# Shared rows for the softmax maxima of a head group, and a regrouped order of score, exponential and value steps

A Trainium2 kernel in raw Bass, reviewed for correctness before it was run.

## The reference

~~~python
import numpy as np
import jax
import jax.numpy as jnp
def _softmax(x, axis=-1):
    return jax.nn.softmax(x, axis=axis)
def _gelu(x):
    return jax.nn.gelu(x, approximate=True)
def _silu(x):
    return jax.nn.silu(x)
def _sigmoid(x):
    return jax.nn.sigmoid(x)
def _layernorm(x, axis=-1, eps=1e-05):
    m = jnp.mean(x, axis=axis, keepdims=True)
    v = jnp.var(x, axis=axis, keepdims=True)
    return (x - m) / jnp.sqrt(v + eps)
def _scatter_add(tgt, idx, src, axis=0):
    return tgt.at[idx].add(src)
def _segment_sum(src, seg, n):
    return jax.ops.segment_sum(src, seg, n)
kernel_name = 'mk_prb_d1_jaxref_r8_7c9216'
def setup_inputs(seed: int=0):
    np.random.seed(seed)
    _w = jnp.asarray
    def _L0_attn_setup():
        import jax, jax.numpy as jnp
        import numpy as np
        B, S, E, H = (2, 256, 256, 16)
        D = E // H
        ROPE_BASE = 10000.0
        def rotate_half(x):
            x1 = x[..., ::2]
            x2 = x[..., 1::2]
            return jnp.stack((-x2, x1), axis=-1).reshape(x.shape[:-1] + (x.shape[-1],))
        def rope_cos_sin(seq_len, head_dim, start_pos=0):
            inv_freq = 1.0 / ROPE_BASE ** (jnp.arange(0, head_dim, 2, dtype=jnp.float32) / head_dim)
            positions = jnp.arange(start_pos, start_pos + seq_len, dtype=jnp.float32)
            freqs = jnp.outer(positions, inv_freq)
            emb = jnp.concatenate([freqs, freqs], axis=-1)
            return (emb[None, None].astype(jnp.float32), emb)
        key = jax.random.key(seed)
        k1, k2, k3 = jax.random.split(key, 3)
        x = jax.random.normal(k1, (B, S, E), dtype=jnp.float32)
        Wqkv = jax.random.normal(k2, (3 * E, E), dtype=jnp.float32) * E ** (-0.5)
        Wout = jax.random.normal(k3, (E, E), dtype=jnp.float32) * E ** (-0.5)
        return {'x': x, 'Wqkv': Wqkv, 'Wout': Wout}
    _L0_attn_in = _L0_attn_setup()
    def _L0_ffn_setup():
        import jax, jax.numpy as jnp
        import numpy as np
        B, S, DIM = (4, 64, 256)
        E, INTER = (32, 128)
        G, TOPK_G, TOPK = (8, 4, 6)
        ROUTE_SCALE = 2.5
        SHARED_INTER = 2 * INTER
        def _gate(xf, gate_w):
            scores = jax.nn.sigmoid(xf @ gate_w.T)
            gs = scores.reshape(-1, G, E // G)
            group_scores = gs.max(axis=-1)
            _, gidx = jax.lax.top_k(group_scores, TOPK_G)
            gmask = jnp.any(jnp.arange(G)[None, None, :] == gidx[:, :, None], axis=1)
            masked = jnp.where(gmask[:, :, None], gs, -jnp.inf).reshape(-1, E)
            _, idx = jax.lax.top_k(masked, TOPK)
            w = jnp.take_along_axis(scores, idx, axis=1)
            w = w / jnp.sum(w, axis=-1, keepdims=True) * ROUTE_SCALE
            return (w, idx)
        key = jax.random.key(seed)
        ks = jax.random.split(key, 8)
        sd = 0.02
        return {'x': jax.random.normal(ks[0], (B, S, DIM), jnp.float32), 'gate_w': jax.random.normal(ks[1], (E, DIM), jnp.float32) * sd, 'w11': jax.random.normal(ks[2], (E, INTER, DIM), jnp.float32) * sd, 'w33': jax.random.normal(ks[3], (E, INTER, DIM), jnp.float32) * sd, 'w22': jax.random.normal(ks[4], (E, DIM, INTER), jnp.float32) * sd, 'sw1': jax.random.normal(ks[5], (SHARED_INTER, DIM), jnp.float32) * sd, 'sw2': jax.random.normal(ks[6], (DIM, SHARED_INTER), jnp.float32) * sd, 'sw3': jax.random.normal(ks[7], (SHARED_INTER, DIM), jnp.float32) * sd}
    _L0_ffn_in = _L0_ffn_setup()
    _d = {'L0_attn_x': _L0_attn_in['x'], 'L0_attn_Wqkv': _L0_attn_in['Wqkv'], 'L0_attn_Wout': _L0_attn_in['Wout'], 'L0_ffn_gate_w': _L0_ffn_in['gate_w'], 'L0_ffn_w11': _L0_ffn_in['w11'], 'L0_ffn_w33': _L0_ffn_in['w33'], 'L0_ffn_w22': _L0_ffn_in['w22'], 'L0_ffn_sw1': _L0_ffn_in['sw1'], 'L0_ffn_sw2': _L0_ffn_in['sw2'], 'L0_ffn_sw3': _L0_ffn_in['sw3']}
    _x0 = _d['L0_attn_x']
    _d['L0_attn_x'] = jax.random.normal(jax.random.fold_in(jax.random.key(seed), 1), (1, 2048, 256), dtype=_x0.dtype)
    del _x0
    return _d
def reference(L0_attn_x, L0_attn_Wqkv, L0_attn_Wout, L0_ffn_gate_w, L0_ffn_w11, L0_ffn_w33, L0_ffn_w22, L0_ffn_sw1, L0_ffn_sw2, L0_ffn_sw3):
    def _L0_attn_ref(x, Wqkv, Wout):
        import jax, jax.numpy as jnp
        import numpy as np
        B, S, E, H = (2, 256, 256, 16)
        D = E // H
        ROPE_BASE = 10000.0
        def rotate_half(x):
            x1 = x[..., ::2]
            x2 = x[..., 1::2]
            return jnp.stack((-x2, x1), axis=-1).reshape(x.shape[:-1] + (x.shape[-1],))
        def rope_cos_sin(seq_len, head_dim, start_pos=0):
            inv_freq = 1.0 / ROPE_BASE ** (jnp.arange(0, head_dim, 2, dtype=jnp.float32) / head_dim)
            positions = jnp.arange(start_pos, start_pos + seq_len, dtype=jnp.float32)
            freqs = jnp.outer(positions, inv_freq)
            emb = jnp.concatenate([freqs, freqs], axis=-1)
            return (emb[None, None].astype(jnp.float32), emb)
        batch, seq_len, emb = x.shape
        scale = D ** (-0.5)
        qkv = x @ Wqkv.T
        qkv = qkv.reshape(batch, seq_len, 3, H, D)
        qkv = jnp.transpose(qkv, (2, 0, 3, 1, 4))
        q, k, v = (qkv[0], qkv[1], qkv[2])
        inv_freq = 1.0 / ROPE_BASE ** (jnp.arange(0, D, 2, dtype=jnp.float32) / D)
        positions = jnp.arange(seq_len, dtype=jnp.float32)
        freqs = jnp.outer(positions, inv_freq)
        emb_ang = jnp.concatenate([freqs, freqs], axis=-1)
        cos = jnp.cos(emb_ang)[None, None]
        sin = jnp.sin(emb_ang)[None, None]
        q = q * cos + rotate_half(q) * sin
        k = k * cos + rotate_half(k) * sin
        scores = jnp.einsum('bhqd,bhkd->bhqk', q, k) * scale
        causal = jnp.arange(seq_len)[None, :] > jnp.arange(seq_len)[:, None]
        scores = jnp.where(causal[None, None], -jnp.inf, scores)
        attn = jax.nn.softmax(scores, axis=-1)
        out = jnp.einsum('bhqk,bhkd->bhqd', attn, v)
        out = jnp.transpose(out, (0, 2, 1, 3)).reshape(batch, seq_len, emb)
        return out @ Wout.T
    def _L0_ffn_ref(x, gate_w, w11, w33, w22, sw1, sw2, sw3):
        import jax, jax.numpy as jnp
        import numpy as np
        B, S, DIM = (4, 64, 256)
        E, INTER = (32, 128)
        G, TOPK_G, TOPK = (8, 4, 6)
        ROUTE_SCALE = 2.5
        SHARED_INTER = 2 * INTER
        def _gate(xf, gate_w):
            scores = jax.nn.sigmoid(xf @ gate_w.T)
            gs = scores.reshape(-1, G, E // G)
            group_scores = gs.max(axis=-1)
            _, gidx = jax.lax.top_k(group_scores, TOPK_G)
            gmask = jnp.any(jnp.arange(G)[None, None, :] == gidx[:, :, None], axis=1)
            masked = jnp.where(gmask[:, :, None], gs, -jnp.inf).reshape(-1, E)
            _, idx = jax.lax.top_k(masked, TOPK)
            w = jnp.take_along_axis(scores, idx, axis=1)
            w = w / jnp.sum(w, axis=-1, keepdims=True) * ROUTE_SCALE
            return (w, idx)
        xf = x.reshape(-1, DIM)
        T = xf.shape[0]
        w, idx = _gate(xf, gate_w)
        c = jnp.zeros((T, E), xf.dtype).at[jnp.arange(T)[:, None], idx].add(w)
        g = jnp.einsum('td,eid->tei', xf, w11)
        u = jnp.einsum('td,eid->tei', xf, w33)
        act = jax.nn.silu(g) * u
        y = jnp.einsum('tei,te,edi->td', act, c, w22)
        shared = jax.nn.silu(xf @ sw1.T) * (xf @ sw3.T) @ sw2.T
        return (y + shared).reshape(x.shape)
    x = L0_attn_x
    xn = _layernorm(x, axis=-1)
    x = x + _L0_attn_ref(xn, L0_attn_Wqkv, L0_attn_Wout) + _L0_ffn_ref(xn, L0_ffn_gate_w, L0_ffn_w11, L0_ffn_w33, L0_ffn_w22, L0_ffn_sw1, L0_ffn_sw2, L0_ffn_sw3)
    return x
_drawn_inputs = setup_inputs
def setup_inputs(seed=0):
    import zlib
    import numpy as np
    out = dict(_drawn_inputs(seed))
    spreads = {}
    factors = {'L0_ffn_gate_w': 5.798,
     'L0_ffn_w11': 5.267,
     'L0_ffn_w33': 5.205,
     'L0_ffn_w22': 5.219,
     'L0_ffn_sw1': 3.82,
     'L0_ffn_sw2': 3.806,
     'L0_ffn_sw3': 3.792}
    for name, (base, spread) in spreads.items():
        noise = np.random.default_rng([zlib.crc32(name.encode()), seed]).standard_normal(out[name].shape)
        drawn = base * np.exp(spread * noise) if base else spread * noise
        out[name] = jnp.asarray(drawn.astype(out[name].dtype))
    for name, factor in factors.items():
        out[name] = (out[name] * factor).astype(out[name].dtype)
    return out
~~~

## The kernel before

This version passed the check below.

Parts that the change does not touch are left out, as marked.

~~~python
from contextlib import ExitStack
import numpy as np
import concourse.bass as bass
from concourse import mybir
ALU = mybir.AluOpType
ACT = mybir.ActivationFunctionType
AX = mybir.AxisListType
F32 = mybir.dt.float32
BF16 = mybir.dt.bfloat16
I32 = mybir.dt.int32
U32 = mybir.dt.uint32
F16 = mybir.dt.float16
P = 128
T = 2048
NT = T // P
D = 256
DC = D // P
H = 16
DH = D // H
HG = 4
NG = H // HG
GW = HG * DH
E = 32
INTER = 128
G = 8
EG = E // G
TOPK_G = 4
TOPK = 6
ROUTE_SCALE = 2.5
EPS = 1e-5
SLOT_TILES = T * TOPK // P + E
SLOTS = SLOT_TILES * P
ATTN_SCALE = DH ** -0.5
TERMS = 6
KQ = TERMS * DH
KM = KQ + 3
CH = 512
NCH = T // CH
TPC = CH // P
QT4 = NT // 4
NB = 4
FT = 4
XR = 8
HOT = 4
XW = D + E
AHEAD = 4
TOKENS_FROM, TOKENS_TO = 8, 50
EXPERTS_AT = (1, NCH - 1)
PROJECT_FROM = 146
VW = 32
MASKED = -1e30
SATURATED = 16.6355
GONE = -1e30
SENTINEL = 1e38
PICKED = 2e38
C_QK, C_V, C_G, C_U, C_L = 0, 2 * D, 3 * D, 4 * D, 5 * D
C_END = C_L + E
EARLY, LATE = slice(0, QT4), slice(QT4, NT)
MIDDLE, LAST = slice(QT4, 2 * QT4), slice(2 * QT4, NT)
SPLIT = 3
SLOT_TERM = ((0, 0, 1, 1, 0, 2), (0, 1, 0, 1, 2, 0))
COLS = 2 * D // P
STORES = 2 * TERMS * 2
ROUTE_PIECES, SLOT_PIECES = 13, 14
def strips(g, c):
    return [("mx", g, c, t, j, p) for t in range(TPC * c, TPC * c + TPC) for j in range(HG // 2) for p in range(c + 1)]
def projections(tiles):
    order = [("oT", tiles[0])]
    for t in tiles:
        if t + 1 in tiles:
            order.append(("oT", t + 1))
        order.append(("oM", t))
    return order
def due(goals, at):
    upto = 0
    for (a0, n0), (a1, n1) in zip(goals, goals[1:]):
        if at > a0:
            upto = n0 + -(-(n1 - n0) * (min(at, a1) - a0) // (a1 - a0))
    return upto
def whole_order():
    key_blocks = [(g, c, kb) for g in range(NG) for c in range(NCH) for kb in range(TPC * (c + 1))]
    scores, score_goals = [], [(0, 0)]
    for c in range(1, NCH):
        scores += strips(0, c)
        score_goals.append((4 * (key_blocks.index((0, c, 0)) - 1), len(scores)))
    score_goals[-1] = (4 * (key_blocks.index((0, NCH - 1, 0)) - 1), len(scores))
    for g in range(1, NG):
        for c in range(NCH):
            scores += strips(g, c)
        score_goals.append((4 * (key_blocks.index((g, NCH - 1, 0)) - 2), len(scores)))
    tokens = [("tok", u) for u in range(NT // 2)]
    token_goals = [(0, 0), (4 * TOKENS_FROM, 0), (4 * TOKENS_TO, len(tokens))]
    ready = NT - TPC
    ends = projections(range(ready))
    end_goals = [(0, 0), (4 * PROJECT_FROM, 0), (4 * (len(key_blocks) - 1), len(ends))]
    chain = [("route", i) for i in range(ROUTE_PIECES)]
    chain += [("counts",), ("slots", 0), ("ranks",)] + [("slots", i) for i in range(1, 7)]
    chain += [("owner",)] + [("slots", i) for i in range(7, SLOT_PIECES)]
    order = []
    for step in strips(0, 0):
        order += [step, chain.pop(0)]
    opening = len(order)
    order += [("mc", 0, 0), ("mt", 0, 0)]
    fills = [[scores, score_goals, 0], [tokens, token_goals, 0], [ends, end_goals, 0]]
    later = []
    at = 0
    def some(everything=False):
        nonlocal at
        at += 1
        for fill in fills:
            steps, goals, done = fill
            upto = len(steps) if everything else max(done, due(goals, at))
            for step in steps[done:upto]:
                order.append(step)
                if step[0] == "mx" and step == strips(step[1], step[2])[-1]:
                    order.append(("mc", *step[1:3]))
                    later.append((at + 4, ("mt", *step[1:3])))
            fill[2] = upto
        for _ in range(2):
            if chain:
                order.append(chain.pop(0))
        for when, step in [x for x in later if x[0] <= at]:
            order.append(step)
            later.remove((when, step))
    def values(pending):
        order.append(("pv", *pending))
        if pending[2] == TPC * (pending[1] + 1) - 1:
            order.append(("oe", *pending[:2]))
            later.append((at + 4, ("ot", *pending[:2])))
            if pending[1] == NCH - 1:
                order.append(("v4", pending[0] + 1))
    pending = []
    for g, c, kb in key_blocks:
        if (g, c, kb) == (*EXPERTS_AT, 0):
            for block in pending:
                values(block)
            pending = []
            before = len(order)
            order.append(later.pop()[1])
        order.append(("st", g, c, kb, 0))
        some()
        order.append(("st", g, c, kb, 1))
        some()
        if len(pending) == 2:
            values(pending.pop(0))
        order.append(("st", g, c, kb, 2))
        some()
        order.append(("st", g, c, kb, 3))
        some()
        pending.append((g, c, kb))
    some(True)
    assert not later and not chain
    order += [("pv", *block) for block in pending] + [("oe", *pending[-1][:2]), ("ot", *pending[-1][:2])]
    return order[:opening], order[opening:before], order[before:] + projections(range(ready, NT))
def places(order, belongs):
    return {step: n for n, step in enumerate(step for step in order if belongs(step))}
def banks_in_turn(order):
    bank_of, last_in, free, n = {}, {}, [4, 5], 0
    for step in order:
        if step == ("slots", SLOT_PIECES - 1):
            free.insert(0, 7)
        elif for_scalar(step):
            b = free.pop(0)
            free.append(b)
            bank_of[step] = (b, last_in.get(b))
            last_in[b] = n
# ... lines 167 to 174 left out
def layer(nc, x, wqkvT, sw1T, sw3T, gateT, sw2T, woutT, wexp, cos, sin, out):
    xn_dram = nc.dram_tensor("normed_rows", [T, XW], F32, kind="Internal").ap()
    term_rows = nc.dram_tensor("term_rows", [2, H, TERMS, DH, T], BF16, kind="Internal").ap()
    yg_dram = nc.dram_tensor("expert_rows", [SLOTS, D], F32, kind="Internal").ap()
    opening, early, late = whole_order()
    order = opening + early + late
    A_AT, D_AT = places(order, for_scalar), places(order, for_vector)
    A_BANK = banks_in_turn(order)
    PV_AT = places(order, lambda step: step[0] == "pv")
    OE_AT = places(order, lambda step: step[0] == "oe")
    MC_AT = places(order, lambda step: step[0] == "mc")
    with ExitStack() as ctx:
        def sb(name, shape, dt=F32):
            return ctx.enter_context(nc.sbuf_tensor(name, shape, dt))
        def sem(name):
            return ctx.enter_context(nc.semaphore(name))
        d_ring = [ctx.enter_context(nc.psum_tensor(f"vector_banks{i}", [P, 2, 512], F32)) for i in range(2)]
        bank = [d_ring[0][:, 0, :], d_ring[0][:, 1, :], d_ring[1][:, 0, :], d_ring[1][:, 1, :]]
        bank += [ctx.enter_context(nc.psum_tensor(f"bank{i}", [P, 512], F32)) for i in range(4, 8)]
# ... lines 194 to 212 left out
        QW = HG * T // 2
        EARLY_WORDS = 15360
# ... lines 215 to 262 left out
        row_i = routing([P, P], I32)
        count_from_0 = counting([P, P], F16)
        count_from_1 = counting([P, P], F16)
        token_i = routing([P, NT], I32)
        token = counting([P, NT])
        hi_i = routing([P, NT, TOPK], U32)
        hi = counting([P, NT, TOPK])
        lo1 = counting([P, NT, TOPK])
        wgt = routing([P, NT, E])
        wsum = sb("wsum", [P, NT])
        triu = sb("triu", [P, P], BF16)
        onesb = sb("onesb", [P, P], BF16)
        ones_e = routing([P, E])
        cnt = routing([P, E], I32)
        pad = routing([P, E])
        ends = sb("ends", [P, E])
        tile_at = sb("tile_at", [P, 1])
        tile_i = sb("tile_i", [P, 1], I32)
        owner = sb("owner", [P, 1])
        owner_cmp = routing([P, E])
        owner_row = sb("owner_row", [1, P], I32)
        ends_row = sb("ends_row", [1, E], I32)
        slot = sb("slot", [P, NT, 8])
        slot_i = sb("slot_i", [P, NT, TOPK], U32)
        tok_i = sb("tok_i", [P, SLOT_TILES], U32)
        slot_w = sb("slot_w", [P, SLOT_TILES])
        tok_sum = sb("tok_sum", [P, SLOT_TILES])
        QK = turned[:, :].bitcast(BF16)
        def q_turned(rows, j, q0, w):
            return QK[rows, j * T + q0:j * T + q0 + w]
        def k_turned(par, rows, j, k0, w):
            at = (1 + par) * HG * T + j * T + k0
            return QK[rows, at:at + w]
# ... lines 296 to 300 left out
        PT = [half[:, i * 2 * CH:(i + 1) * 2 * CH].rearrange("p (h q) -> p h q", q=CH)
# ... lines 302 to 320 left out
        OVER_Y = (0, 1)
# ... lines 322 to 337 left out
        def _(sp):
            def load_x(tiles, arrived):
                sp.dma_start(res[:, tiles, :], x[tiles.start * P:tiles.stop * P, :].rearrange("(t p) d -> p t d", p=P)
                             ).then_inc(s[arrived], 16)
            load_x(EARLY, "x_in")
            for dst, src, width in ((C_QK, wqkvT, 3 * D), (C_G, sw1T, D), (C_U, sw3T, D), (C_L, gateT, E)):
                sp.dma_start(wcat[:, :, dst:dst + width],
                             src.rearrange("(c p) n -> p c n", p=P)).then_inc(s["w_in"], 16)
            load_x(MIDDLE, "middle_in")
            load_x(LAST, "last_in")
            sp.dma_start(cos_sb[:, :, :], cos.rearrange("(t p) n -> p t n", p=P)).then_inc(s["tables_in"], 16)
            sp.dma_start(sin_sb[:, :, :], sin.rearrange("(t p) n -> p t n", p=P)).then_inc(s["tables_in"], 16)
            sp.dma_start(sw2[:, :, :], sw2T.rearrange("(c p) n -> p c n", p=P)).then_inc(s["w2_in"], 16)
            sp.dma_start(wout[:, :, :], woutT.rearrange("(c p) n -> p c n", p=P)).then_inc(s["w2_in"], 16)
            sp.wait_ge(s["ident_made"], 1)
            sp.dma_start(QK[KQ:KM, HG * T:2 * HG * T].rearrange("p (a n) -> p a n", n=P),
                         onesb[0:KM - KQ, :].unsqueeze(1).to_broadcast([KM - KQ, HG * T // P, P])).then_inc(s["ones_made"], 16)
            def load_terms(kind, g, c):
                at, arrived = (0, q_in[c]) if kind == 0 else ((1 + parity(g)) * HG * T, k_in[parity(g)][c])
                sp.dma_start(QK[0:KQ, at:at + HG * T].rearrange("p (h q) -> p h q", q=T)[:, :, c * CH:(c + 1) * CH],
                             term_rows[kind, g * HG:(g + 1) * HG, :, :, c * CH:(c + 1) * CH].rearrange("h s d t -> (s d) h t")
                             ).then_inc(arrived, 16)
            def store_weights(quarter):
                sp.wait_ge(s["routed"], quarter + 1)
                rows = xn_dram[quarter * QT4 * P:(quarter + 1) * QT4 * P, :].rearrange("(t p) d -> p t d", p=P)
                sp.dma_start(rows[:, :, D:XW], wgt[:, quarter * QT4:(quarter + 1) * QT4, :]).then_inc(s["weights_stored"], 16)
            def used(g, c):
                sp.wait_ge(s["scalar_bank_full"], A_AT["st", g, c, TPC * (c + 1) - 1, HG - 1] + 1)
            for quarter in range(4):
                sp.wait_ge(s["xn_ready"], QT4 * (quarter + 1))
# ... lines 368 to 372 left out
                for kind in range(2):
                    for place, n in enumerate(SLOT_TERM[kind]):
                        for half in range(2):
                            sp.dma_start(term_rows[kind, half * H // 2:(half + 1) * H // 2, place, :, quarter * CH:(quarter + 1) * CH],
                                         staged[quarter % 2][:, n, 2 * kind + half, :]).then_inc(s["terms_stored"], 16)
                sp.wait_ge(s["terms_stored"], 16 * STORES * (quarter + 1))
                for kind in range(2):
                    load_terms(kind, 0, quarter)
            def load(e, b, first=False):
                if not first:
                    end = sp.value_load(ends_row[0:1, bass.ds(e - NB, 1)], min_val=1, max_val=SLOT_TILES + 1)
                if not first or b:
                    sp.wait_ge(s["weights_in"], 16 * e)
                if not first:
                    sp.wait_ge(s["y_done"], end)
                    e = sp.snap(e, min_val=0, max_val=E - 1)
                sp.dma_start(wt[:, b, :], wexp[bass.ds(e, 1), :, :].rearrange("e p n -> (e p) n")).then_inc(s["weights_in"], 16)
            sp.wait_ge(s["shared_added"], NT)
            for c in range(NCH):
                load_terms(1, 1, c)
            sp.wait_ge(s["ones_made"], 16)
            sp.dma_start(QK[KQ:KM, 2 * HG * T:3 * HG * T], QK[KQ:KM, HG * T:2 * HG * T]).then_inc(s["ones_in"], 16)
            store_weights(3)
            sp.wait_ge(s["plan_ready"], 1)
            sp.wait_ge(s["xn_stored"], 16 * 4)
            for b in range(NB):
                load(b, b, True)
            for c in range(NCH):
                used(0, c)
                load_terms(0, 1, c)
            for c in range(NCH):
                load_terms(1, 2, c)
            for c in range(NCH - 1):
# ... lines 406 to 418 left out
                sp.wait_ge(s["vector_bank_read"], D_AT["oM", t] + 1)
                sp.dma_start(out[t * P:(t + 1) * P, :], res[:, t, :]).then_inc(s["written"], 16)
            sp.wait_ge(s["written"], 16 * NT)
        @block.gpsimd
        def _(gp):
            gp.memset(V4[:, :, :, :], 0.0)
            gp.memset(ident[:, :], 0.0)
            gp.memset(identb[:, :], 0.0)
            gp.memset(mask_q[:, :], 0.0)
            gp.memset(mask_k[:, :], 0.0)
            gp.memset(triu[:, :], 1.0)
            gp.memset(onesb[:, :], 1.0)
            gp.memset(ones_e[:, :], 1.0)
            gp.memset(gx[:, :, G:], SENTINEL)
            gp.memset(ex[:, :, E:], SENTINEL)
            gp.iota(tile_i[:, :], [[0, 1]], base=0, channel_multiplier=P)
            gp.iota(row_i[:, :], [[1, P]], base=0, channel_multiplier=0)
            gp.iota(token_i[:, :], [[P, NT]], base=0, channel_multiplier=1)
            gp.drain()
            gp.tensor_copy(count_from_0[:, :], row_i[:, :])
            gp.tensor_copy(token[:, :], token_i[:, :])
            gp.drain()
            gp.tensor_scalar(count_from_1[:, :], count_from_0[:, :], 1.0, None, ALU.add)
            gp.drain()
            gp.memset(V4[:, :, :, DH:DH + 1], 1.0)
            for m in (ident, identb):
                gp.affine_select(out=m[:, :], in_=m[:, :], compare_op=ALU.not_equal, fill=1.0, base=0,
                                 pattern=[[-1, P]], channel_multiplier=1)
            gp.affine_select(out=mask_q[:, :], in_=mask_q[:, :], compare_op=ALU.is_ge, fill=MASKED, base=0,
                             pattern=[[-1, P]], channel_multiplier=1)
            gp.affine_select(out=mask_k[:, :], in_=mask_k[:, :], compare_op=ALU.is_ge, fill=MASKED, base=0,
                             pattern=[[1, P]], channel_multiplier=-1)
            gp.affine_select(out=triu[:, :], in_=triu[:, :], compare_op=ALU.is_gt, fill=0.0, base=0,
                             pattern=[[1, P]], channel_multiplier=-1)
            gp.tensor_copy(tile_at[:, :], tile_i[:, :]).then_inc(s["ident_made"], 1)
            def split_terms(t, b):
                gp.wait_ge(s["qk_ready"], t + 1)
                if t >= 2:
                    gp.wait_ge(s["terms_turned"], 2 * (t - 1))
                gp.tensor_copy(split[b][:, 0, :], qk[b][:, :])
                gp.drain()
                gp.tensor_tensor(left[:, :], qk[b][:, :], split[b][:, 0, :], ALU.subtract)
                gp.drain()
                gp.tensor_copy(split[b][:, 1, :], left[:, :])
                gp.drain()
                gp.tensor_tensor(split[b][:, 2, :], left[:, :], split[b][:, 1, :], ALU.subtract).then_inc(s["terms_made"], 1)
                gp.drain()
# ... lines 466 to 517 left out
        def _(act):
            A = nc.scalar.activation
            def copy(dst, src):
                return A(dst, src, ACT.Copy)
            def norm(t):
                A(xn_all[:, t, :], res[:, t, :], ACT.Identity, bias=shift[:, t:t + 1], scale=rstd[:, t:t + 1]
                  ).then_inc(s["xn_ready"], 1)
            def row_turned(t, b, early=False):
                act.wait_ge(s["xT_psum"], t + 1)
                if not early:
                    act.wait_ge(s["proj_done"], t - 1)
                copy(xT[b][:, :, :], bank[0][:, 0:D].rearrange("p (c n) -> p c n", n=P)).then_inc(s["xT_ready"], 1)
            def proj_read(t, b, early=False):
                act.wait_ge(s["proj_done"], t + 1)
                if not early:
                    act.wait_ge(s["act_ready"], t - 1)
                A(th[b][:, :], bank[3 + b][:, D:2 * D], ACT.Tanh, scale=0.5)
                A(g1[b][:, :], bank[3 + b][:, D:2 * D], ACT.Copy, scale=0.5)
                copy(v_all[:, bass.ds(t, 1), :].rearrange("p a n -> p (a n)"), bank[3 + b][:, 0:D])
                copy(u1[b][:, :], bank[5][:, 0:D])
                copy(logit[:, bass.ds(t, 1), :].rearrange("p a n -> p (a n)"), bank[5][:, D:D + E]).then_inc(s["proj_read"], 1)
            def hidden_turned(t, b, early=False):
                act.wait_ge(s["hT_psum"], t + 1)
                if not early:
                    act.wait_ge(s["shared_done"], t - 1)
                copy(hT[b][:, :, :], bank[7][:, 0:D].rearrange("p (c n) -> p c n", n=P)).then_inc(s["hT_ready"], 1)
            def terms_turned(t, kind):
                act.wait_ge(s["terms_turned"], 2 * t + (1 if kind else 2))
                if t >= 2 * QT4:
                    act.wait_ge(s["terms_stored"], 16 * STORES * (t // QT4 - 1))
                copy(staged[t // QT4 % 2][:, :, 2 * kind:2 * kind + 2, t % QT4 * P:(t % QT4 + 1) * P],
                     term_bank(t, kind)).then_inc(s["terms_read"], 1)
            def gate_exp(quarter):
                act.drain()
                A(sig[:, bass.ds(QT4 * quarter, QT4), :], logit[:, bass.ds(QT4 * quarter, QT4), :], ACT.Exp,
                  scale=-1.0).then_inc(s["sig_exp"], 1)
            act.wait_ge(s["var_ready"], 1)
            A(root[:, EARLY], var[:, EARLY], ACT.Sqrt).then_inc(s["root_ready"], 1)
            act.wait_ge(s["scales_ready"], 1)
            for t in range(QT4):
                norm(t)
            row_turned(0, 0, True)
            for t in range(NT):
# ... lines 561 to 565 left out
                if t == 0:
                    act.wait_ge(s["var_ready"], 2)
                    A(root[:, LATE], var[:, LATE], ACT.Sqrt).then_inc(s["root_ready"], 1)
                proj_read(t, t % 2, t < 2)
                if t:
                    hidden_turned(t - 1, (t - 1) % 2, t - 1 < 2)
                if t == 1:
                    act.wait_ge(s["scales_ready"], 2)
                for n in ((QT4, QT4 + 1) if t == 1 else (t + QT4,) if 1 < t < NT - QT4 else ()):
                    norm(n)
# ... lines 576 to 585 left out
            def attend(steps, pvs, score_steps, stores_under_way=False):
                for step in steps:
                    n = A_AT.get(step)
                    if step[0] == "pv":
                        pvs += 1
                    elif step[0] == "oe":
                        _, g, c = step
                        act.wait_ge(s["pv_done"], pvs)
                        before_it = [x for x in OE_AT if OE_AT[x] == OE_AT[step] - 1]
                        if before_it:
                            act.wait_ge(s["vector_bank_full"], D_AT["ot", before_it[0][1], before_it[0][2]] + 1)
                        copy(oT[:, :], pv_bank[:, :]).then_inc(s["o_read"], 1)
                    elif step[0] == "st":
                        _, g, c, kb, h = step
                        width = min(CH, CH - (kb - TPC * c) * P)
                        v = score_steps
                        score_steps += 1
                        act.wait_ge(s["scalar_bank_full"], n + 1)
                        if pvs >= 2:
                            act.wait_ge(s["pv_done"], pvs - (h >= 2))
                        if stores_under_way and v // 2 % 6 in OVER_Y:
                            for b in range(2):
                                act.wait_ge(y_stored[b], 16 * (SLOT_TILES // (2 * FT)))
                            stores_under_way = False
                        A(PT[v // 2 % 6][:, v % 2, 0:width], bank[A_BANK[step][0]][:, 0:width], ACT.Exp).then_inc(s["scalar_bank_read"], 1)
                    elif step[0] == "v4":
                        act.wait_ge(s["pv_done"], pvs)
                        take_v(step[1])
                return pvs, score_steps
            take_v(0)
            pvs, score_steps = attend(early, 0, 0)
            def gate(n):
                act.wait_ge(s["gu_done"], n + 1)
                if n >= 2:
                    act.wait_ge(s["exp_h_ready"], n - 1)
                A(eth[n % 2][:, :], bank[2 + n % 2][:, 0:INTER], ACT.Tanh, scale=0.5).then_inc(s["gate_ready"], 1)
            def turn(n):
                act.wait_ge(s["exp_hT_psum"], n + 1)
                if n >= 2:
                    act.wait_ge(s["y_done"], n)
                copy(ehT[n % 2][:, :], bank[4 + n % 2][:, 0:P]).then_inc(s["exp_hT_ready"], 1)
            def keep_y(n):
                h = n // FT % 2
                act.wait_ge(s["y_done"], n + 2)
                if n % FT == 0 and n >= 2 * FT:
                    act.wait_ge(y_stored[h], 16 * (n // (2 * FT)))
                copy(ysb[h][:, n % FT, :], bank[6 + n % 2][:, 0:D]).then_inc(s["y_read"], 1)
                if n % FT == FT - 1:
                    act.wait_ge(s["y_read"], n + 1)
                    act.dma_start(yg_dram[(n - FT + 1) * P:(n + 1) * P, :].rearrange("(a p) d -> p a d", p=P),
                                  ysb[h][:, :, :]).then_inc(y_stored[h], 16)
# ... lines 637 to 645 left out
        def _(dve):
            V = nc.vector
# ... lines 648 to 763 left out
            def find_slots():
# ... lines 765 to 787 left out
                yield
                V.tensor_scalar(owner[:, :], owner[:, :], float(E - 1), None, ALU.min).then_inc(s["owner_ready"], 1)
                V.tensor_tensor(key[:, :, :], key[:, :, :], pickb[:, :, :], ALU.mult)
                dve.drain()
# ... lines 792 to 816 left out
            def attend(steps):
                for step in steps:
# ... lines 819 to 830 left out
                    elif step[0] == "mc":
                        c = step[2]
                        dve.drain()
                        V.tensor_reduce(mneg[:, :].rearrange("p (t h) -> p t h", h=HG), mpart[:, :, :, 0:c + 1], AX.X, ALU.max)
                        dve.drain()
                        V.tensor_scalar(mcat[:, :, 0], mneg[:, :], -1.0, None, ALU.mult)
                        dve.drain()
                        V.scalar_tensor_tensor(out=mrem[:, :], in0=mneg[:, :], scalar=-1.0, in1=mcat[:, :, 0],
                                               op0=ALU.mult, op1=ALU.subtract)
                        dve.drain()
                        V.tensor_copy(mcat[:, :, 1], mrem[:, :])
                        dve.drain()
                        V.tensor_tensor(mcat[:, :, 2], mrem[:, :], mcat[:, :, 1], ALU.subtract).then_inc(s["mcat_ready"], 1)
                    elif step[0] == "mt":
                        _, g, c = step
                        dve.wait_ge(s["vector_bank_full"], n + 1)
                        V.tensor_copy(QK[KQ:KM, 0:HG * T].rearrange("p (h q) -> p h q", q=T)[:, :, c * CH:(c + 1) * CH],
                                      ring[KQ:KM, :, :].rearrange("p a b -> p (a b)").bitcast(BF16).rearrange("p (h q) -> p h q", q=CH)
                                      ).then_inc(s["vector_bank_read"], 1)
                    elif step[0] == "oT":
                        t = step[1]
                        dve.wait_ge(s["vector_bank_full"], n + 1)
                        V.tensor_copy(otT[t % 2][:, :, :], ring[:, 0, 0:D].rearrange("p (c n) -> p c n", n=P)
                                      ).then_inc(s["vector_bank_read"], 1)
                    elif step[0] == "oM":
                        t = step[1]
                        dve.wait_ge(s["vector_bank_full"], n + 1)
                        dve.wait_ge(combined[t % TPC], 16 * TOPK * (t // TPC + 1))
                        V.tensor_tensor(res[:, t, :], res[:, t, :], ring[:, 0, 0:D], ALU.add).then_inc(s["vector_bank_read"], 1)
                    elif step[0] == "ot":
                        _, g, c = step
                        dve.wait_ge(s["vector_bank_full"], n + 1)
                        o4 = ring[:, 0, :].rearrange("p (t h v) -> p t h v", t=TPC, h=HG)
                        V.reciprocal(rden[:, :, :], o4[:, :, :, DH])
                        dve.drain()
# ... lines 866 to 868 left out
                    elif step[0] == "tok":
# ... lines 870 to 872 left out
                        if u == 0:
                            V.tensor_copy(tok_sum[:, :], ring[:, 0, 0:SLOT_TILES]).then_inc(s["vector_bank_read"], 1)
                        else:
                            V.tensor_tensor(tok_sum[:, :], tok_sum[:, :], ring[:, 0, 0:SLOT_TILES], ALU.add).then_inc(s["vector_bank_read"], 1)
                        if u == NT // 2 - 1:
                            dve.drain()
# ... lines 879 to 906 left out
        def _(pe):
            mm = nc.tensor.matmul
            def turn(dst, src, eye):
                return nc.tensor.transpose(dst, src, eye)
            def turn_row(t, first=False):
                pe.wait_ge(s["xn_ready"], t + 1)
                if not first:
# ... lines 914 to 916 left out
                last.then_inc(s["xT_psum"], 1)
            def proj(t, b, first=False, early=False):
                pe.wait_ge(s["xT_ready"], t + 1)
                if not early:
# ... lines 921 to 929 left out
                last.then_inc(s["proj_done"], 1)
            def turn_hidden(t, b, first=False):
                pe.wait_ge(s["act_ready"], t + 1)
                if not first:
# ... lines 934 to 936 left out
                last.then_inc(s["hT_psum"], 1)
            def shared_down(t, b, first=False):
                pe.wait_ge(s["hT_ready"], t + 1)
                if not first:
# ... lines 941 to 944 left out
            def turn_terms(t, kind):
                pe.wait_ge(s["terms_made"], t + 1)
                if kind:
                    pe.wait_ge(s["hT_ready"], min(t + 1 + (t >= NT - 2), NT))
                    if t == NT - 1:
                        pe.wait_ge(s["terms_read"], 2 * NT - 3)
                elif t < NT - 2:
                    pe.wait_ge(s["xT_ready"], min(t + 4, NT))
                for n in range(SPLIT):
                    for a in range(2):
# ... lines 955 to 982 left out
            def attend(steps):
                for step in steps:
# ... lines 985 to 998 left out
                    if step[0] == "mx":
                        _, g, c, t, j, p = step
                        w = CH if p < c else (t % TPC + 1) * P
                        if step == strips(g, c)[0]:
                            pe.wait_ge(q_in[c], 16 * (g + 1))
                            pe.wait_ge(k_in[parity(g)][c], 16 * (g // 2 + 1))
                        par = parity(g)
                        for h in range(2):
                            last = mm(ring[:, h, 0:w], q_turned(slice(0, KQ), 2 * j + h, t * P, P),
                                      k_turned(par, slice(0, KQ), 2 * j + h, p * CH, w), start=True, stop=p < c)
                            if p == c:
                                last = mm(ring[:, h, w - P:w], identb[:, :], mask_q[:, :], start=False, stop=True)
                        last.then_inc(full, 1)
                    elif step[0] == "mt":
                        _, g, c = step
                        pe.wait_ge(s["mcat_ready"], MC_AT["mc", g, c] + 1)
                        for j in range(HG):
                            for t in range(TPC):
                                k = j % 2 * TPC + t
                                last = turn(ring[KQ:KM, j // 2, :].bitcast(BF16)[:, k * P:(k + 1) * P],
                                            mcat[:, t * HG + j, :], identb[:, :])
                        last.then_inc(full, 1)
                    elif step[0] == "st":
                        _, g, c, kb, h = step
                        off = max(0, kb - TPC * c) * P
                        if kb == 0 and h == 0:
                            pe.wait_ge(s["vector_bank_read"], D_AT["mt", g, c] + 1)
                            if c == 0 and g == 0:
                                pe.wait_ge(s["ones_made"], 16)
                            if c == 0 and g == 1:
                                pe.wait_ge(s["ones_in"], 16)
                        diag = kb >= TPC * c
                        last = mm(ring[:, 0:CH - off], k_turned(parity(g), slice(0, KM), h, kb * P, P),
                                  q_turned(slice(0, KM), h, c * CH + off, CH - off), start=True, stop=not diag)
                        if diag:
                            last = mm(ring[:, 0:P], identb[:, :], mask_k[:, :], start=False, stop=True)
                        last.then_inc(full, 1)
                    elif step[0] == "pv":
                        _, g, c, kb = step
                        off = max(0, kb - TPC * c) * P
                        v = PV_AT[step]
                        if kb == 0 and c == 0:
                            pe.wait_ge(s["v4_ready"], g + 1)
                        if v == 0:
                            pe.wait_ge(s["shared_added"], NT)
                        if kb == 0 and v:
                            pe.wait_ge(s["o_read"], OE_AT["oe", g, c])
                        pe.wait_ge(s["scalar_bank_read"], A_AT["st", g, c, kb, HG - 1] + 1)
                        for h in range(HG):
                            last = mm(pv_bank[VW * h:VW * (h + 1), off:CH], V4[:, kb, h, :],
                                      PT[(2 * v + h // 2) % 6][:, h % 2, 0:CH - off],
                                      start=kb == 0, stop=kb == TPC * (c + 1) - 1, skip_group_check=True)
                        last.then_inc(s["pv_done"], 1)
                    elif step[0] == "ot":
                        _, g, c = step
# ... lines 1054 to 1057 left out
                    elif step[0] == "oT":
                        t = step[1]
                        pe.wait_ge(s["vector_bank_read"], D_AT["ot", NG - 1, t // TPC] + 1)
                        for c in range(DC):
                            last = turn(ring[:, 0, c * P:(c + 1) * P], o_all[:, t, c * P:(c + 1) * P], ident[:, :])
# ... lines 1063 to 1091 left out
                    elif step[0] == "owner":
                        pe.wait_ge(s["ranks_read"], 1)
                        pe.wait_ge(s["owner_ready"], 1)
                        mm(gu_bank[0:1, 256:256 + P], owner[:, 0:1], ident[:, :], start=True, stop=True).then_inc(s["owner_psum"], 1)
            pe.wait_ge(s["rope_done"], NT)
            pe.wait_ge(s["proj_read"], NT)
# ... lines 1098 to 1121 left out
            def hidden(n):
                pe.wait_ge(s["exp_h_ready"], n + 1)
                if n == 0:
                    pe.wait_ge(s["scalar_bank_read"], 1 + max(A_AT[step] for step in early if step in A_AT))
                turn(bank[4 + n % 2][:, 0:P], eh[n % 2][:, :], ident[:, :]).then_inc(s["exp_hT_psum"], 1)
            def down(n):
                at = weights(n) % NB * (3 * D)
# ... lines 1129 to 1133 left out
                mm(bank[6 + n % 2][:, 0:D], ehT[n % 2][:, :], wt_flat[:, bass.ds(at + 2 * D, D)],
                   start=True, stop=True).then_inc(s["y_done"], 1)
            pe.sem_inc(s["y_done"], 1)
            for n in range(SLOT_TILES + 3):
# ... lines 1138 to 1155 left out
def kernel(L0_attn_x, L0_attn_Wqkv, L0_attn_Wout, L0_ffn_gate_w, L0_ffn_w11, L0_ffn_w33, L0_ffn_w22,
# ... lines 1157 to 1177 left out
    args = [nc.dram_tensor(n, a.shape, mybir.dt.from_np(a.dtype), kind="ExternalInput").ap() for n, a in arrays.items()]
    out = nc.dram_tensor("out", [T, D], F32, kind="ExternalOutput").ap()
# ... lines 1180 to 1183 left out
~~~

## The change

The change turns the negated row maxima of all four heads of a group with one transpose per token tile instead of one per head and tile. It keeps the twelve resulting rows under every head's queries and lets a block of ones and zeros in the keys (`own_rows`) pick out the three rows of the head in question. It also reorders the attention schedule: the four score steps of a key block run together, and value products are issued two blocks at a time after every even key block. Filler work is paced in eighths of a step so that the average stays at four per key block.

~~~diff
--- before.py
+++ after.py
@@ -32,9 +32,9 @@
 SLOTS = SLOT_TILES * P
 ATTN_SCALE = DH ** -0.5
 TERMS = 6
 KQ = TERMS * DH
-KM = KQ + 3
+KM = KQ + 3 * HG
 CH = 512
 NCH = T // CH
 TPC = CH // P
 QT4 = NT // 4
@@ -74,9 +74,9 @@
 def due(goals, at):
     upto = 0
     for (a0, n0), (a1, n1) in zip(goals, goals[1:]):
         if at > a0:
-            upto = n0 + -(-(n1 - n0) * (min(at, a1) - a0) // (a1 - a0))
+            upto = n0 + int(-(-(n1 - n0) * (min(at, a1) - a0) // (a1 - a0)))
     return upto
 def whole_order():
     key_blocks = [(g, c, kb) for g in range(NG) for c in range(NCH) for kb in range(TPC * (c + 1))]
     scores, score_goals = [], [(0, 0)]
@@ -103,11 +103,11 @@
     order += [("mc", 0, 0), ("mt", 0, 0)]
     fills = [[scores, score_goals, 0], [tokens, token_goals, 0], [ends, end_goals, 0]]
     later = []
     at = 0
-    def some(everything=False):
+    def some(eighths, everything=False):
         nonlocal at
-        at += 1
+        at += eighths / 8
         for fill in fills:
             steps, goals, done = fill
             upto = len(steps) if everything else max(done, due(goals, at))
             for step in steps[done:upto]:
@@ -136,20 +136,18 @@
                 values(block)
             pending = []
             before = len(order)
             order.append(later.pop()[1])
-        order.append(("st", g, c, kb, 0))
-        some()
-        order.append(("st", g, c, kb, 1))
-        some()
-        if len(pending) == 2:
-            values(pending.pop(0))
-        order.append(("st", g, c, kb, 2))
-        some()
-        order.append(("st", g, c, kb, 3))
-        some()
+        for h in range(HG):
+            order.append(("st", g, c, kb, h))
+            some(6)
+        if kb % 2 == 0:
+            if len(pending) == 2:
+                values(pending.pop(0))
+                values(pending.pop(0))
+            some(16)
         pending.append((g, c, kb))
-    some(True)
+    some(0, True)
     assert not later and not chain
     order += [("pv", *block) for block in pending] + [("oe", *pending[-1][:2]), ("ot", *pending[-1][:2])]
     return order[:opening], order[opening:before], order[before:] + projections(range(ready, NT))
 def places(order, belongs):
@@ -271,8 +269,9 @@
         wgt = routing([P, NT, E])
         wsum = sb("wsum", [P, NT])
         triu = sb("triu", [P, P], BF16)
         onesb = sb("onesb", [P, P], BF16)
+        own_rows = before([P, HG, P], BF16)
         ones_e = routing([P, E])
         cnt = routing([P, E], I32)
         pad = routing([P, E])
         ends = sb("ends", [P, E])
@@ -349,10 +348,11 @@
             sp.dma_start(sin_sb[:, :, :], sin.rearrange("(t p) n -> p t n", p=P)).then_inc(s["tables_in"], 16)
             sp.dma_start(sw2[:, :, :], sw2T.rearrange("(c p) n -> p c n", p=P)).then_inc(s["w2_in"], 16)
             sp.dma_start(wout[:, :, :], woutT.rearrange("(c p) n -> p c n", p=P)).then_inc(s["w2_in"], 16)
             sp.wait_ge(s["ident_made"], 1)
-            sp.dma_start(QK[KQ:KM, HG * T:2 * HG * T].rearrange("p (a n) -> p a n", n=P),
-                         onesb[0:KM - KQ, :].unsqueeze(1).to_broadcast([KM - KQ, HG * T // P, P])).then_inc(s["ones_made"], 16)
+            for h in range(HG):
+                sp.dma_start(k_turned(0, slice(KQ, KM), h, 0, T).rearrange("p (a n) -> p a n", n=P),
+                             own_rows[0:KM - KQ, h:h + 1, :].to_broadcast([KM - KQ, T // P, P])).then_inc(s["ones_made"], 16)
             def load_terms(kind, g, c):
                 at, arrived = (0, q_in[c]) if kind == 0 else ((1 + parity(g)) * HG * T, k_in[parity(g)][c])
                 sp.dma_start(QK[0:KQ, at:at + HG * T].rearrange("p (h q) -> p h q", q=T)[:, :, c * CH:(c + 1) * CH],
                              term_rows[kind, g * HG:(g + 1) * HG, :, :, c * CH:(c + 1) * CH].rearrange("h s d t -> (s d) h t")
@@ -389,9 +389,9 @@
                 sp.dma_start(wt[:, b, :], wexp[bass.ds(e, 1), :, :].rearrange("e p n -> (e p) n")).then_inc(s["weights_in"], 16)
             sp.wait_ge(s["shared_added"], NT)
             for c in range(NCH):
                 load_terms(1, 1, c)
-            sp.wait_ge(s["ones_made"], 16)
+            sp.wait_ge(s["ones_made"], 16 * HG)
             sp.dma_start(QK[KQ:KM, 2 * HG * T:3 * HG * T], QK[KQ:KM, HG * T:2 * HG * T]).then_inc(s["ones_in"], 16)
             store_weights(3)
             sp.wait_ge(s["plan_ready"], 1)
             sp.wait_ge(s["xn_stored"], 16 * 4)
@@ -427,8 +427,9 @@
             gp.memset(mask_q[:, :], 0.0)
             gp.memset(mask_k[:, :], 0.0)
             gp.memset(triu[:, :], 1.0)
             gp.memset(onesb[:, :], 1.0)
+            gp.memset(own_rows[:, :, :], 1.0)
             gp.memset(ones_e[:, :], 1.0)
             gp.memset(gx[:, :, G:], SENTINEL)
             gp.memset(ex[:, :, E:], SENTINEL)
             gp.iota(tile_i[:, :], [[0, 1]], base=0, channel_multiplier=P)
@@ -449,8 +450,14 @@
             gp.affine_select(out=mask_k[:, :], in_=mask_k[:, :], compare_op=ALU.is_ge, fill=MASKED, base=0,
                              pattern=[[1, P]], channel_multiplier=-1)
             gp.affine_select(out=triu[:, :], in_=triu[:, :], compare_op=ALU.is_gt, fill=0.0, base=0,
                              pattern=[[1, P]], channel_multiplier=-1)
+            gp.affine_select(out=own_rows[:, :, :], in_=own_rows[:, :, :], compare_op=ALU.is_ge, fill=0.0, base=0,
+                             pattern=[[-3, HG], [0, P]], channel_multiplier=1)
+            gp.drain()
+            gp.affine_select(out=own_rows[:, :, :], in_=own_rows[:, :, :], compare_op=ALU.is_ge, fill=0.0, base=2,
+                             pattern=[[3, HG], [0, P]], channel_multiplier=-1)
+            gp.drain()
             gp.tensor_copy(tile_at[:, :], tile_i[:, :]).then_inc(s["ident_made"], 1)
             def split_terms(t, b):
                 gp.wait_ge(s["qk_ready"], t + 1)
                 if t >= 2:
@@ -600,10 +607,10 @@
                         width = min(CH, CH - (kb - TPC * c) * P)
                         v = score_steps
                         score_steps += 1
                         act.wait_ge(s["scalar_bank_full"], n + 1)
-                        if pvs >= 2:
-                            act.wait_ge(s["pv_done"], pvs - (h >= 2))
+                        if v // HG >= 3:
+                            act.wait_ge(s["pv_done"], v // HG - 2)
                         if stores_under_way and v // 2 % 6 in OVER_Y:
                             for b in range(2):
                                 act.wait_ge(y_stored[b], 16 * (SLOT_TILES // (2 * FT)))
                             stores_under_way = False
@@ -844,9 +851,9 @@
                     elif step[0] == "mt":
                         _, g, c = step
                         dve.wait_ge(s["vector_bank_full"], n + 1)
                         V.tensor_copy(QK[KQ:KM, 0:HG * T].rearrange("p (h q) -> p h q", q=T)[:, :, c * CH:(c + 1) * CH],
-                                      ring[KQ:KM, :, :].rearrange("p a b -> p (a b)").bitcast(BF16).rearrange("p (h q) -> p h q", q=CH)
+                                      ring[KQ:KM, 0, :].bitcast(BF16)[:, 0:CH].unsqueeze(1).to_broadcast([KM - KQ, HG, CH])
                                       ).then_inc(s["vector_bank_read"], 1)
                     elif step[0] == "oT":
                         t = step[1]
                         dve.wait_ge(s["vector_bank_full"], n + 1)
@@ -1011,21 +1018,19 @@
                         last.then_inc(full, 1)
                     elif step[0] == "mt":
                         _, g, c = step
                         pe.wait_ge(s["mcat_ready"], MC_AT["mc", g, c] + 1)
-                        for j in range(HG):
-                            for t in range(TPC):
-                                k = j % 2 * TPC + t
-                                last = turn(ring[KQ:KM, j // 2, :].bitcast(BF16)[:, k * P:(k + 1) * P],
-                                            mcat[:, t * HG + j, :], identb[:, :])
+                        for t in range(TPC):
+                            last = turn(ring[KQ:KM, 0, :].bitcast(BF16)[:, t * P:(t + 1) * P],
+                                        mcat[:, t * HG:(t + 1) * HG, :].rearrange("p h i -> p (h i)"), identb[:, :])
                         last.then_inc(full, 1)
                     elif step[0] == "st":
                         _, g, c, kb, h = step
                         off = max(0, kb - TPC * c) * P
                         if kb == 0 and h == 0:
                             pe.wait_ge(s["vector_bank_read"], D_AT["mt", g, c] + 1)
                             if c == 0 and g == 0:
-                                pe.wait_ge(s["ones_made"], 16)
+                                pe.wait_ge(s["ones_made"], 16 * HG)
                             if c == 0 and g == 1:
                                 pe.wait_ge(s["ones_in"], 16)
                         diag = kb >= TPC * c
                         last = mm(ring[:, 0:CH - off], k_turned(parity(g), slice(0, KM), h, kb * P, P),
~~~

## The check

The check is the build for the chip, then a run in the instruction-level simulator with its race detector on. The run must end, and the outputs must be finite and agree with the reference within bounds. The ways it can end:

A. it passes
B. a data race: two accesses to the same memory (SBUF, PSUM or DRAM) that nothing orders, a PSUM bank conflict among them
C. a semaphore race: a wait that different increments can meet, or an increment or clear that is not ordered with a wait and can change what the wait sees
D. deadlock or hang: instructions wait on each other for ever, whether the build finds the cycle, the simulator stops, or the run times out
E. NaN or inf turns up in an output or on the way
F. wrong values: finite, but they differ from the reference by more than the check allows
G. a read of memory that was never written or still holds another tile's data, or an access out of bounds
H. the build refuses the kernel: no space, an operand or instruction that the hardware rules do not allow, or a check of the builder such as low-precision accumulation
I. the chip stops the program with an error

## The review, before the run

**Selector rows.** The first `affine_select` keeps p >= 3h and the second keeps p <= 3h+2, so head h owns rows 3h to 3h+2. `mcat[:, t * HG:(t + 1) * HG, :]` flattened as `(h i)` gives the same row order. KM is 96+12 = 108, which fits 128 partitions. Both selects are drained before `ident_made`, and the first follows the memset across an earlier drain. Foreign rows multiply finite maxima by zero. Safe.

**`ones_made`.** Four DMAs add 64. Both waits now ask `16 * HG`, which only full completion meets. Safe.

**`mt` data path.** The transposes write 12 partitions from 96 in `ring[KQ:KM, 0, :]`, at 128-element steps of a bf16 view. DVE copies the first CH elements broadcast over the heads. Shapes agree.

**PT slots.** Six halves hold three key blocks. Block k on ScalarE waits for `pv_done` >= k-2, which is the value product of block k-3. Products for blocks 2m-2 and 2m-1 come after the scores of block 2m, so each awaited product is earlier in PE order. Safe.

**Value, `oe` and expert boundary.** Each (g, c) has an even number of blocks, so pairs never straddle two. At `EXPERTS_AT`, `pending` still holds (1,2,10) and (1,2,11). Draining them adds `ot` (1,2), which `later.pop()` takes. Safe.

**`own_rows` storage.** `before` is an allocator that is not shown. Space and later reuse cannot be fully closed.

**Schedule pacing: the place that deserves the least trust.** PE's first score step of a (g, c) waits for `D_AT["mt", g, c] + 1`, and PE itself must issue that `mt` first. So `mt` must precede `("st", g, c, 0, 0)` in `order`. It is queued at `at + 4` when the last strip is placed, and the goals still say `4 * (key_blocks.index((0, c, 0)) - 1)`.

The old code stepped `at` by one. For (0, 1) the index is 4 and the goal is at 12. The last strip fell at 12, `mt` was due at 16, and `at` was 16 at the end of block 3. It fitted with nothing to spare.

The new values of `at` are:
- block 0: 0.75, 1.5, 2.25, 3, 5
- block 1: 5.75, 6.5, 7.25, 8
- block 2: 8.75, 9.5, 10.25, 11, 13
- block 3: 13.75, 14.5, 15.25, 16

Sixteen strips are due over twelve units. At 11, `due` gives ceil(16*11/12) = 15. The sixteenth strip is placed at 13, because `some(16)` jumps over 12. Then `mc` follows and `mt` (0, 1) is queued for 17.

At 16 it is not released. `("st", 0, 1, 0, 0)` is appended, `at` becomes 16.75, `("st", 0, 1, 0, 1)` is appended, and only at 17.5 does `mt` enter `order`.

PE therefore stops at `("st", 0, 1, 0, 0)` on `vector_bank_read`. DVE can supply that count only after reading the `mt` bank, for which it waits on `vector_bank_full`. PE would raise that with the `mt` transposes behind its own stopped wait. PE and DVE wait on each other, and ScalarE and the rest stop behind them. This is the unsatisfiable set of waits that the Trainium skill's "Debugging Trainium Hangs" page names as a kernel-level cause.

The other strips do not suffer. For (0, 2), 24 strips over 32 units are done by 43, so `mt` is due at 47, before 48. For (0, 3), 32 strips over 48 units leave similar room. Later groups have a goal two blocks ahead. One misplaced step is enough, and no assertion compares `mt` with its scores: `assert not later and not chain` still holds.

**Numerics.** Float pacing is exact, since all values are multiples of a quarter and `int()` restores slice indices. The terms of each head are unchanged.

Chances: A 6%, B 4%, C 1%, D 82%, E 1%, F 1%, G 1%, H 4%, I 0%.

Forecast: D

## The result

The version deadlocked.

~~~text
DeadlockException: Deadlock detected!
simulate(): machine quiescent with 37 timeline(s) still parked — deadlock:
  core 0 I-10922: parked on DeviceAcquire { device: Engine { engine: PE, component: WAIT_STAGE }, role: OTHER, parts: DeviceParts { mask: 65535, mode: 0 } }
  core 0 I-10922: parked on SemWait { wait: SyncWait { sync_type: semaphore, id: 148, ant_name: Some("vector_bank_read"), wait_mode: sem_ge_imm, wait_value: Some(31), wait_reg: None }, receive_overhead_ns: 29 }
  core 0 I-10924: parked on DeviceAcquire { device: Engine { engine: PE, component: WAIT_STAGE }, role: OTHER, parts: DeviceParts { mask: 65535, mode: 0 } }
  core 0 I-10925: parked on DeviceAcquire { device: Engine { engine: PE, component: WAIT_STAGE }, role: OTHER, parts: DeviceParts { mask: 65535, mode: 0 } }
  core 0 I-10927: parked on DeviceAcquire { device: Engine { engine: PE, component: WAIT_STAGE }, role: OTHER, parts: DeviceParts { mask: 65535, mode: 0 } }
  core 0 I-10929: parked on DeviceAcquire { device: Engine { engine: PE, component: WAIT_STAGE }, role: OTHER, parts: DeviceParts { mask: 65535, mode: 0 } }
  core 0 I-10930: parked on DeviceAcquire { device: Engine { engine: PE, component: WAIT_STAGE }, role: OTHER, parts: DeviceParts { mask: 65535, mode: 0 } }
  core 0 I-10932: parked on DeviceAcquire { device: Engine { engine: PE, component: WAIT_STAGE }, role: OTHER, parts: DeviceParts { mask: 65535, mode: 0 } }
  core 0 I-215: parked on SemWait { wait: SyncWait { sync_type: semaphore, id: 149, ant_name: Some("scalar_bank_full"), wait_mode: sem_ge_imm, wait_value: Some(48), wait_reg: None }, receive_overhead_ns: 0 }
  core 0 I-4393: parked on SemWait { wait: SyncWait { sync_type: semaphore, id: 149, ant_name: Some("scalar_bank_full"), wait_mode: sem_ge_imm, wait_value: Some(17), wait_reg: None }, receive_overhead_ns: 4 }
  core 0 I-699: parked on SemWait { wait: SyncWait { sync_type: semaphore, id: 147, ant_name: Some("vector_bank_full"), wait_mode: sem_ge_imm, wait_value: Some(44), wait_reg: None }, receive_overhead_ns: 35 }
  core 0 I-700: parked on DeviceAcquire { device: Engine { engine: Pool, component: WAIT_STAGE }, role: OTHER, parts: DeviceParts { mask: 65535, mode: 0 } }
  core 0 I-701: parked on DeviceAcquire { device: Engine { engine: Pool, component: WAIT_STAGE }, role: OTHER, parts: DeviceParts { mask: 65535, mode: 0 } }
  core 0 I-702: parked on DeviceAcquire { device: Engine { engine: Pool, component: WAIT_STAGE }, role: OTHER, parts: DeviceParts { mask: 65535, mode: 0 } }
[cut]
~~~

## The repair

A later version passed the same check. Against the failing version:

~~~diff
--- before.py
+++ after.py
@@ -131,18 +131,21 @@
                 order.append(("v4", pending[0] + 1))
     pending = []
     for g, c, kb in key_blocks:
         if (g, c, kb) == (*EXPERTS_AT, 0):
             for block in pending:
                 values(block)
             pending = []
             before = len(order)
             order.append(later.pop()[1])
+        for when, step in [x for x in later if kb == 0 and x[1] == ("mt", g, c)]:
+            order.append(step)
+            later.remove((when, step))
         for h in range(HG):
             order.append(("st", g, c, kb, h))
             some(6)
         if kb % 2 == 0:
             if len(pending) == 2:
                 values(pending.pop(0))
                 values(pending.pop(0))
             some(16)
         pending.append((g, c, kb))
~~~

## Why

**The fault.** PE's first score step of a (g, c) begins with `pe.wait_ge(s["vector_bank_read"], D_AT["mt", g, c] + 1)`. PE also issues that `mt` itself. So `mt` must stand before `("st", g, c, 0, 0)` in `order`, and, except for (0, 0), whose `mt` is placed outright before the first key block, only the pacing in `whole_order` sees to that.

Before the change, `some` advanced `at` by 1. The last strip of (0, 1) fell at the goal, 12. Its `mt` was due at 16, and `at` was 16 when block 3 of (0, 0) ended. The margin was zero.

After the change `some(6)` adds 0.75 and `some(16)` adds 2. Block 2 goes 8.75, 9.5, 10.25, 11, 13. At 11, `due` gives 15 of the 16 strips. The sixteenth is placed at 13, so `later.append((at + 4, ...))` queues `mt` for 17. Block 3 ends at 16 without releasing it.

**The message, by count.** Vector-bank steps in `order` up to `mt` (0, 1) are:
- 8 strips in the opening and one `mt` before the first key block;
- 19 fill strips by `at` 16, which are all 16 of (0, 1) and 3 of (0, 2);
- then `("st", 0, 1, 0, 0)` is appended;
- the 20th fill strip at 16.75, then `("st", 0, 1, 0, 1)`;
- the 21st fill strip at 17.5, and after it `mt` (0, 1).

So `mt` has index 8 + 1 + 21 = 30, and the wait is for 31. The tool shows I-10922 parked on `vector_bank_read` with value 31, at PE's wait stage.

In PE's code order the waiter, `("st", 0, 1, 0, 0)`, comes first. Two strips and the `mt` come after it. At the stop PE has issued 28 vector-bank steps, so at most 28 can have been read. PE waits for DVE's reads, and DVE needs fills that stand behind PE's own wait.

The other waits fit. Sixteen score steps of (0, 0) are done, so the wait for `scalar_bank_full` 17 is for `("st", 0, 1, 0, 0)`. The wait for 48 equals `used(0, 1)`, since 16 + 32 = 48. The wait for `vector_bank_full` 44 also lies beyond 28. The code behind that wait is left out, so its step is not identified.

**The repair.** At `kb == 0` the added loop takes a queued `("mt", g, c)` out of `later` and appends it before the four score steps. For (0, 1) its index becomes 28, and it stands ahead of its waiter in PE's stream. This cures the order itself and does not merely hide it from the check. By the goals, (0, 2) releases its `mt` at 47.25 before 48, and (0, 3) at 95.25 before 96. Only the (0, 1) step needs to move.

The loop helps only if the last strip, and so `mc`, is already placed. It does not pull strips forward.

The repair leaves the selector rows, `KM`, `own_rows`, the single transpose per tile, the `ones_made` counts, the `pv_done` wait and the pairing of value steps as they were. The repaired version passed with all of them, and none of them decides where `mt` stands in `order`, so they did not cause this deadlock.

**Not settled.** The tool text is cut, and DVE's own parked wait does not appear under its name. The bodies of `for_vector`, `for_scalar` and the DVE `mx` branch are left out, though the match at 31 supports the count of vector-bank steps, and 17 and 48 fit a scalar count of score steps alone.

## On a chip

It would hang on a chip as well, because PE's wait can be met only through instructions behind it in PE's own stream, and execution would end in a timeout. This rests on the wait order in the code and on the Trainium skill's "Debugging Trainium Hangs" page, which lists an unsatisfiable set of semaphore waits as a cause of kernel hangs; not run on a chip.

## The review in hindsight

The review was right, in letter and in cause. The deciding step was to turn the pacing into a list of actual `at` values and see that `some(16)` jumps from 11 to 13 over the goal at 12. From there `mt` (0, 1) is due at 17, while block 3 ends at 16.

One detail was loose. The review has DVE waiting on `vector_bank_full` for the `mt` bank. Two strips of (0, 2), placed at 16.75 and 17.5, also stand between PE's stopped score step and the `mt`, so DVE should be held at the first of those. The DVE branch for strips is left out, so this is by the count only. The cycle is the same.

The review could have gone one step further and counted the vector-bank steps. That gives 30 before the `+ 1`, which is the value 31 in the message.

## What to carry to other kernels

When a generated schedule changes its pacing, list the actual counter values and check each deadline against them, because an equal average can still step over a goal. Where an engine waits for the result of a step that it must issue itself, check that the step comes earlier in that engine's own order. An assertion that queues end empty does not show this, so place or assert the producer explicitly before its first consumer.
